# A change to a kernel

A Trainium2 kernel in Tile for eight cores. Each change is traced through the code before it is run; then its result is given, and at the end why.

## The inputs

From the reference program:

~~~python
kernel_name = 'mk_perceiver_d1_seqx_r4_ab7ae9'
~~~

The reference program's inputs, by name, type and shape, before any split over the cores:

~~~text
x: bfloat16 [1, 128, 256]
ctx_1024: bfloat16 [1, 12544, 256]
L0_xattn_W: bfloat16 [256, 256]
L0_xattn_b: bfloat16 [256]
L0_attn_proj_w: bfloat16 [256, 768]
L0_attn_proj_b: bfloat16 [768]
L0_attn_filter_time: bfloat16 [2, 1, 512, 256]
L0_ffn_norm_g: bfloat16 [256]
L0_ffn_norm_b: bfloat16 [256]
L0_ffn_slot_g: bfloat16 [256]
L0_ffn_slot_b: bfloat16 [256]
L0_ffn_scale: bfloat16 [1]
L0_ffn_slot_embeds: bfloat16 [16, 64, 256]
L0_ffn_Wg: bfloat16 [16, 256, 512]
L0_ffn_bg: bfloat16 [16, 512]
L0_ffn_Wu: bfloat16 [16, 256, 512]
L0_ffn_bu: bfloat16 [16, 512]
L0_ffn_Wd: bfloat16 [16, 512, 256]
L0_ffn_bd: bfloat16 [16, 256]
~~~

## The kernel

This version passes the check below.

~~~python
import numpy as np
import ml_dtypes
import concourse.bass as bass
from concourse import masks, mybir
BF = mybir.dt.bfloat16
F32 = mybir.dt.float32
AF = mybir.ActivationFunctionType
OP = mybir.AluOpType
AX = mybir.AxisListType
ALL = ("core_a", "core_b", "hbm")
EPS = 1e-5
KP = 112
GROUPS = ((4, 3), (4, 3))
def input_shard_spec():
    return {
        "ctx_1024": (None, ALL, None),
        "L0_attn_filter_time": (None, None, None, ALL),
        "L0_ffn_slot_embeds": (ALL, None, None),
        "L0_ffn_Wg": (ALL, None, None),
        "L0_ffn_bg": (ALL, None),
        "L0_ffn_Wu": (ALL, None, None),
        "L0_ffn_bu": (ALL, None),
        "L0_ffn_Wd": (ALL, None, None),
        "L0_ffn_bd": (ALL, None),
    }
def _constants():
    l = np.arange(128)
    th = np.pi * np.outer(l, 2 * l + 1) / 256.0
    fwd = np.concatenate([np.cos(th), -np.sin(th), np.sin(th)], 1)
    inv = np.concatenate([np.cos(th).T, -np.sin(th).T], 1) / 128.0
    sel = (l[:, None] % 16 == np.arange(16)[None, :]).astype(np.float64)
    pick8 = np.zeros((8, 512))
    for k in range(8):
        pick8[k, 64 * k : 64 * k + 64] = 1
    pick2 = np.zeros((8, 128))
    pick2[0, :64] = 1
    pick2[1, 64:] = 1
    a = np.concatenate([fwd, inv, sel], 1)
    b = np.concatenate([pick8, pick2], 1)
    return a.astype(ml_dtypes.bfloat16), b.astype(ml_dtypes.bfloat16)
def kernel(tc, ins, outs):
    nc = tc.nc
    out = outs[0]
    ctxd = ins["ctx_1024"]
    ca, cb = _constants()
    ctab = nc.inline_tensor(ca, name="ctab")
    btab = nc.inline_tensor(cb, name="btab")
    E = mybir.EngineType
    with (
        tc.sbuf_pool(name="sb", bufs=1) as sb,
        tc.psum_pool(name="pt", bufs=2) as pt,
        tc.psum_pool(name="pss", bufs=4) as pss,
        tc.psum_pool(name="po", bufs=2) as po,
    ):
        cnt = [0]
        def S(shape, dt=BF, nm="t"):
            cnt[0] += 1
            return sb.tile(shape, dt, name=f"{nm}{cnt[0]}")
        def PT():
            return pt.tile([128, 512], F32, name="ptb")
        def PS():
            return pss.tile([128, 512], F32, name="psb")
        def PO():
            return po.tile([128, 512], F32, name="pob")
        mm = nc.tensor.matmul
        V = nc.vector
        A = nc.scalar
        gmx = S([128, 8], F32, "gmx")
        orecv = S([128, 257], BF, "orecv")
        x1 = S([128, 256], BF, "x1")
        hyr = S([128, 8, 32], BF, "hyr")
        cst = S([128, 8, 2], F32, "cst")
        etr = S([128, 8, 128], BF, "etr")
        eor = [S([128, 8, 128], BF, "eor") for _ in range(2)]
        with (
            tc.collective(
                replica_groups=[list(range(8))],
                shared_outs=[gmx[:], orecv[:], x1[:], hyr[:], cst[:], etr[:], eor[0][:], eor[1][:]],
                sems=8,
            ) as cc,
            tc.manual_schedule(engines={E.PE, E.DVE, E.Activation, E.SP}),
        ):
            sems = list(cc.sems)
            def send(k, dst, src, **pat):
                inc = cc.remote_dma_broadcast_einops(dst, src, remote_sem=sems[k], **pat)
                cc.wait_inc(sems[k], inc, acquire=[dst])
            x = S([128, 256], BF, "x")
            nc.sync.dma_start(out=x[:], in_=ins["x"][0])
            W = S([128, 2, 256], BF, "W")
            A.dma_start(out=W[:], in_=ins["L0_xattn_W"][:].rearrange("(h p) d -> p h d", p=128))
            ident32 = S([128, 128], F32, "id32")
            masks.make_identity(nc, ident32[:])
            zt = S([128, 512], BF, "zt")
            V.memset(zt[:], 0.0)
            xb = S([128, 2], BF, "xb")
            with nc.allow_non_contiguous_dma(reason="per-channel vectors, one element per partition"):
                nc.gpsimd.dma_start(out=xb[:], in_=ins["L0_xattn_b"][:].rearrange("(h p) -> p h", p=128))
            ctx = []
            csrc = ctxd[0].rearrange("(p j) d -> p j d", p=KP)
            j0 = 0
            for ci, n in enumerate(GROUPS[0] + GROUPS[1]):
                t = S([KP, n, 258], BF, "ctx")
                eng = nc.sync if ci % 2 == 0 else A
                eng.dma_start(out=t[:, :, 0:256], in_=csrc[:, j0 : j0 + n, :])
                nc.gpsimd.memset(t[:, :, 256:258], 1.0)
                ctx.append((t, n))
                j0 += n
            A.preload_act_table_set("natural_log_exp_and_others")
            pid = nc.gpsimd.partition_id()
            wp = S([128, 2, 3, 32], BF, "wp")
            for h in range(2):
                nc.gpsimd.dma_start(
                    out=wp[:, h, :, :],
                    in_=ins["L0_attn_proj_w"].rearrange("(h p) (t c) -> h p t c", p=128, t=3)[h, :, :, bass.ds(pid * 32, 32)],
                )
            pb = S([1, 3, 32], BF, "pb")
            nc.gpsimd.dma_start(
                out=pb[:], in_=ins["L0_attn_proj_b"][:].unsqueeze(0).rearrange("a (t c) -> a t c", t=3)[:, :, bass.ds(pid * 32, 32)]
            )
            xr = S([16, 256], BF, "xr")
            nc.gpsimd.dma_start(out=xr[:], in_=ins["x"][0][bass.ds(pid * 16, 16), :])
            C = S([128, 656], BF, "C")
            nc.sync.dma_start(out=C[:], in_=ctab[:, :])
            fwd = C[:, 0:256]
            sin = C[:, 256:384]
            inv = C[:, 384:640]
            sel = C[:, 640:656]
            filt = S([128, 2, 32], BF, "filt")
            nc.sync.dma_start(out=filt[:], in_=ins["L0_attn_filter_time"][:, 0, 0:128, :].rearrange("s l c -> l s c"))
            se = S([128, 256], BF, "se")
            nc.sync.dma_start(out=se[:], in_=ins["L0_ffn_slot_embeds"][:].rearrange("e s d -> (e s) d"))
            vcols = S([128, 8], BF, "vcols")
            scol = S([128, 1], BF, "scol")
            with nc.allow_non_contiguous_dma(reason="per-channel vectors, one element per partition"):
                for i, nm in enumerate(("L0_ffn_norm_g", "L0_ffn_norm_b", "L0_ffn_slot_g", "L0_ffn_slot_b")):
                    nc.sync.dma_start(out=vcols[:, 2 * i : 2 * i + 2], in_=ins[nm][:].rearrange("(h p) -> p h", p=128))
                nc.sync.dma_start(out=scol[:], in_=ins["L0_ffn_scale"][:].unsqueeze(0).partition_broadcast(128))
            B = S([8, 640], BF, "B")
            pick8 = B[:, 0:512]
            pick2 = B[:, 512:640]
            nc.sync.dma_start(out=B[:], in_=btab[:, :])
            bgt = S([8, 128], BF, "bg")
            nc.sync.dma_start(out=bgt[:], in_=ins["L0_ffn_bg"][:].rearrange("e (c f) -> (e c) f", f=128))
            but = S([8, 128], BF, "bu")
            nc.sync.dma_start(out=but[:], in_=ins["L0_ffn_bu"][:].rearrange("e (c f) -> (e c) f", f=128))
            bdt = S([2, 256], BF, "bd")
            nc.sync.dma_start(out=bdt[:], in_=ins["L0_ffn_bd"][:, :])
            Wg = S([128, 2, 2, 512], BF, "Wg")
            Wu = S([128, 2, 2, 512], BF, "Wu")
            Wd = S([128, 2, 4, 256], BF, "Wd")
            for e in range(2):
                nc.sync.dma_start(out=Wg[:, e], in_=ins["L0_ffn_Wg"][e].rearrange("(h p) f -> p h f", p=128))
            for e in range(2):
                nc.sync.dma_start(out=Wu[:, e], in_=ins["L0_ffn_Wu"][e].rearrange("(h p) f -> p h f", p=128))
            for e in range(2):
                nc.sync.dma_start(out=Wd[:, e], in_=ins["L0_ffn_Wd"][e].rearrange("(c p) o -> p c o", p=128))
            def ln_stats(src, n, eps, mulv):
                st = S([n, 6], F32, "st")
                V.bn_stats(out=st[:], in_=src)
                mv = S([n, 2], F32, "mv")
                V.bn_aggr(out=mv[:], in_=st[:])
                lg = S([n, 1], F32, "lg")
                A.activation(out=lg[:], in_=mv[:, 1:2], func=AF.Ln, bias=eps[0:n, :], scale=mulv)
                rs = S([n, 1], F32, "rs")
                A.activation(out=rs[:], in_=lg[:], func=AF.Exp, scale=-0.5)
                return mv, rs
            def normalize(dst, src, mv, rs):
                V.tensor_scalar(out=dst, in0=src, scalar1=mv[:, 0:1], scalar2=rs[:, 0:1], op0=OP.subtract, op1=OP.mult)
            def transposed(src):
                p = PT()
                pb_ = p[:].bitcast(BF)
                for h in range(2):
                    nc.tensor.transpose(out=pb_[:, h * 128 : h * 128 + 128], in_=src[:, h * 128 : h * 128 + 128], identity=ident[:])
                return pb_
            def spin(n):
                p = PO()
                for _ in range(n):
                    mm(p[:], lhsT=zt[:, 0:128], rhs=zt[:], start=True, stop=True)
            ident = S([128, 128], BF, "ident")
            o256 = S([128, 128], BF, "o256")
            V.memset(o256[:], 1.0 / 256)
            V.tensor_copy(out=ident[:], in_=ident32[:])
            eps1 = S([128, 1], F32, "eps1")
            V.memset(eps1[:], EPS)
            eps2 = S([128, 1], F32, "eps2")
            V.memset(eps2[:], EPS * EPS)
            on1 = S([128, 128], BF, "on1")
            V.memset(on1[:], 1.0)
            spin(5)
            mv, rs = ln_stats(x[:], 128, eps1, 1.0)
            xn = S([128, 256], BF, "xn")
            normalize(xn[:], x[:], mv, rs)
            Msb = S([128, 2, 2, 128], BF, "M")
            for h1 in range(2):
                mps = PS()
                for h in range(2):
                    mm(mps[:, 0:256], lhsT=W[:, h, h1 * 128 : h1 * 128 + 128], rhs=W[:, h, :], start=h == 0, stop=h == 1)
                A.copy(out=Msb[:, h1], in_=mps[:, 0:256].rearrange("d (p e) -> d e p", e=2))
            bwp = PO()
            for e in range(2):
                for h in range(2):
                    mm(bwp[:, e : e + 1], lhsT=W[:, h, :].rearrange("k (p e) -> k e p", e=2)[:, e, :], rhs=xb[:, h : h + 1], start=h == 0, stop=h == 1)
            bw = S([128, 2], F32, "bw")
            def ctx_t(i, copy):
                t, n = ctx[i]
                tp = PT()
                for j in range(n):
                    nc.tensor.transpose(out=tp[:, j * KP : (j + 1) * KP], in_=t[:, j, 0:256].bitcast(F32), identity=ident32[0:KP, 0:KP])
                cT = S([128, n * KP], F32, "cT")
                copy(out=cT[:], in_=tp[:, 0 : n * KP])
                return cT[:].bitcast(BF).rearrange("p (k e) -> p e k", e=2)
            xtp = transposed(xn)
            xnT = S([128, 2, 128], BF, "xnT")
            V.tensor_copy(out=xnT[:], in_=xtp[:, 0:256])
            c0 = ctx_t(0, A.copy)
            V.tensor_copy(out=bw[:], in_=bwp[:, 0:2])
            qps = PO()
            for e in range(2):
                for h in range(2):
                    mm(qps[:, e * 128 : e * 128 + 128], lhsT=Msb[:, h, e, :], rhs=xnT[:, h, :], start=h == 0, stop=h == 1)
            qT = S([128, 2, 128], BF, "qT")
            V.tensor_scalar(out=qT[:, 0], in0=qps[:, 0:128], scalar1=bw[:, 0:1], scalar2=None, op0=OP.add)
            V.tensor_scalar(out=qT[:, 1], in0=qps[:, 128:256], scalar1=bw[:, 1:2], scalar2=None, op0=OP.add)
            c1 = ctx_t(1, V.tensor_copy)
            nm = S([128, 2], F32, "nm")
            mx = S([128, 4], F32, "mx")
            def score(i, cTb):
                n = ctx[i][1]
                sp = PS()
                for e in range(2):
                    mm(sp[:, 0 : n * KP], lhsT=qT[:, e, :], rhs=cTb[:, e, :], start=e == 0, stop=e == 1)
                return sp
            def rowmax(i, sp):
                V.reduce_max(out=mx[:, i : i + 1], in_=sp[:, 0 : ctx[i][1] * KP], axis=AX.X)
            def probs(i, sp):
                n = ctx[i][1]
                P = S([128, n * KP], BF, "P")
                A.activation(out=P[:], in_=sp[:, 0 : n * KP], func=AF.Exp, bias=nm[:, i // 2 : i // 2 + 1], scale=1.0)
                return P
            def p_t(i, P, copy):
                n = ctx[i][1]
                pp = PT()
                ppb = pp[:].bitcast(BF)
                for j in range(n):
                    nc.tensor.transpose(out=ppb[0:KP, j * 128 : j * 128 + 128], in_=P[:, j * KP : (j + 1) * KP], identity=ident[:])
                PTs = S([KP, n * 128], BF, "PT")
                copy(out=PTs[:], in_=ppb[0:KP, 0 : n * 128])
                return PTs
            def pv(i, PTs, o):
                t, n = ctx[i]
                for j in range(n):
                    mm(o[:, 0:257], lhsT=PTs[:, j * 128 : j * 128 + 128], rhs=t[:, j, 0:257], start=i % 2 == 0 and j == 0, stop=i % 2 == 1 and j == n - 1)
            s0 = score(0, c0)
            rowmax(0, s0)
            c2 = ctx_t(2, A.copy)
            s1 = score(1, c1)
            rowmax(1, s1)
            V.tensor_reduce(out=nm[:, 0:1], in_=mx[:, 0:2], axis=AX.X, op=OP.max, negate=True)
            c3 = ctx_t(3, V.tensor_copy)
            P0 = probs(0, s0)
            s2 = score(2, c2)
            rowmax(2, s2)
            P1 = probs(1, s1)
            s3 = score(3, c3)
            T0 = p_t(0, P0, V.tensor_copy)
            rowmax(3, s3)
            V.tensor_reduce(out=nm[:, 1:2], in_=mx[:, 2:4], axis=AX.X, op=OP.max, negate=True)
            nml = S([128, 1], F32, "nml")
            V.tensor_reduce(out=nml[:], in_=nm[:], axis=AX.X, op=OP.min)
            send(0, gmx[:], nml[:], repeat="R p c -> S p (R c)")
            OA = PO()
            pv(0, T0, OA)
            T1 = p_t(1, P1, V.tensor_copy)
            P2 = probs(2, s2)
            pv(1, T1, OA)
            T2 = p_t(2, P2, V.tensor_copy)
            P3 = probs(3, s3)
            OB = PO()
            pv(2, T2, OB)
            T3 = p_t(3, P3, V.tensor_copy)
            pv(3, T3, OB)
            ng = S([128, 1], F32, "ng")
            V.tensor_reduce(out=ng[:], in_=gmx[:], axis=AX.X, op=OP.min)
            eg = S([128, 2], F32, "eg")
            A.activation(out=eg[:], in_=nm[:], func=AF.Exp, bias=ng[:], scale=-1.0)
            otmp = S([128, 257], F32, "otmp")
            A.activation(out=otmp[:], in_=OA[:, 0:257], func=AF.Copy, scale=eg[:, 0:1])
            osend = S([128, 257], BF, "osend")
            V.scalar_tensor_tensor(out=osend[:], in0=OB[:, 0:257], scalar=eg[:, 1:2], in1=otmp[:], op0=OP.mult, op1=OP.add)
            send(1, orecv[:], osend[:], rearrange="R (S p) f -> S (R p) f")
            fps = PO()
            for k, lh in enumerate((fwd[:, 0:128], sin, fwd[:, 128:256], fwd[:, 0:128])):
                mm(fps[:, k * 64 : k * 64 + 64], lhsT=lh, rhs=filt[:].rearrange("p s c -> p (s c)"), start=True, stop=True)
            wmp = PO()
            for h in range(2):
                mm(wmp[:, 0:96], lhsT=o256[:], rhs=wp[:, h].rearrange("p t c -> p (t c)"), start=h == 0, stop=h == 1)
            F4 = S([128, 4, 2, 32], F32, "F4")
            A.copy(out=F4[:], in_=fps[:, 0:256])
            w2 = S([128, 2, 96], BF, "w2")
            V.tensor_tensor(out=w2[:], in0=wp[:].rearrange("p h t c -> p h (t c)"), in1=wmp[:, 0:96].unsqueeze(1).to_broadcast([128, 2, 96]), op=OP.subtract)
            mvs, rss = ln_stats(se[:], 128, eps1, 1.0)
            sn = S([128, 256], BF, "sn")
            normalize(sn[:], se[:], mvs, rss)
            stp = transposed(sn)
            gps = PS()
            ups = PS()
            mm(gps[:], lhsT=bgt[:], rhs=pick8, start=True, stop=False, skip_group_check=True)
            rps = PS()
            mm(rps[0:16, 0:257], lhsT=sel, rhs=orecv[:], start=True, stop=True)
            rz = S([16, 1], F32, "rz")
            V.reciprocal(out=rz[:], in_=rps[0:16, 256:257])
            x1s = S([16, 256], BF, "x1s")
            V.scalar_tensor_tensor(out=x1s[:], in0=rps[0:16, 0:256], scalar=rz[:], in1=xr[:], op0=OP.mult, op1=OP.add)
            send(2, x1[:], x1s[:], repeat="R p f -> S (R p) f")
            cols = S([128, 8], F32, "cols")
            V.tensor_copy(out=cols[:], in_=vcols[:])
            sc32 = S([128, 1], F32, "sc32")
            V.tensor_copy(out=sc32[:], in_=scol[:])
            sgs = S([128, 4], F32, "sgs")
            V.tensor_scalar(out=sgs[:], in0=cols[:, 4:8], scalar1=sc32[:], scalar2=None, op0=OP.mult)
            seP = S([128, 2, 128], BF, "seP")
            seG = S([128, 2, 128], BF, "seG")
            for h in range(2):
                V.tensor_scalar(
                    out=seP[:, h], in0=stp[:, h * 128 : h * 128 + 128], scalar1=sgs[:, h : h + 1], scalar2=sgs[:, 2 + h : 3 + h], op0=OP.mult, op1=OP.add
                )
                A.activation(out=seG[:, h], in_=seP[:, h], func=AF.Copy, scale=cols[:, h : h + 1])
            pbp = PO()
            mm(pbp[:, 0:96], lhsT=on1[0:1, :], rhs=pb[:].rearrange("a t c -> a (t c)"), start=True, stop=True)
            pbB = S([128, 96], F32, "pbB")
            A.copy(out=pbB[:], in_=pbp[:, 0:96])
            mm(ups[:], lhsT=but[:], rhs=pick8, start=True, stop=False, skip_group_check=True)
            xp = transposed(x1)
            x1T = S([128, 2, 128], BF, "x1T")
            A.copy(out=x1T[:], in_=xp[:, 0:256])
            mv, rs = ln_stats(x1[:], 128, eps1, 1.0)
            pps = PO()
            for h in range(2):
                mm(pps[:, 0:96], lhsT=x1T[:, h, :], rhs=w2[:, h], start=h == 0, stop=h == 1)
            v = S([128, 32], BF, "v0")
            V.scalar_tensor_tensor(out=v[:], in0=pps[:, 0:32], scalar=rs[:], in1=pbB[:, 0:32], op0=OP.mult, op1=OP.add)
            pg = S([128, 64], F32, "pg")
            V.scalar_tensor_tensor(out=pg[:], in0=pps[:, 32:96], scalar=rs[:], in1=pbB[:, 32:96], op0=OP.mult, op1=OP.add)
            for s in range(2):
                vp = PT()
                for q in range(2):
                    mm(vp[:, q * 32 : q * 32 + 32], lhsT=fwd[:, q * 128 : q * 128 + 128], rhs=v[:], start=True, stop=True)
                pr = S([128, 2, 2, 32], BF, "pr")
                V.tensor_tensor(
                    out=pr[:],
                    in0=vp[:, 0:64].rearrange("p (b c) -> p b c", b=2).unsqueeze(1).to_broadcast([128, 2, 2, 32]),
                    in1=F4[:, :, s, :].rearrange("p (a b) c -> p a b c", a=2),
                    op=OP.mult,
                )
                yp = PO()
                for q in range(4):
                    mm(yp[:, 0:32], lhsT=inv[:, (q // 2) * 128 : (q // 2) * 128 + 128], rhs=pr[:, q // 2, q % 2, :], start=q == 0, stop=q == 3)
                v = S([128, 32], BF, "v")
                V.tensor_tensor(out=v[:], in0=yp[:, 0:32], in1=pg[:, s * 32 : s * 32 + 32], op=OP.mult)
            send(3, hyr[:], v[:], repeat="R p f -> S p R f")
            lns = PS()
            for h in range(2):
                mm(lns[:, 0:128], lhsT=vcols[:, 2 + h : 3 + h].to_broadcast([128, 128]), rhs=seP[:, h], start=h == 0, stop=False)
            for dst, w in ((gps, Wg), (ups, Wu)):
                for e in range(2):
                    for c in range(4):
                        k = e * 4 + c
                        for h in range(2):
                            mm(
                                dst[:, k * 64 : k * 64 + 64],
                                lhsT=w[:, e, h, c * 128 : c * 128 + 128],
                                rhs=vcols[:, 2 + h : 3 + h].to_broadcast([128, 64]),
                                start=False,
                                stop=False,
                                skip_group_check=True,
                            )
            x2 = S([128, 256], BF, "x2")
            V.tensor_tensor(out=x2[:], in0=x1[:], in1=hyr[:].rearrange("p r c -> p (r c)"), op=OP.add)
            mv, rs = ln_stats(x2[:], 128, eps2, 1.0 + EPS)
            gn = S([128, 256], BF, "gn")
            normalize(gn[:], x2[:], mv, rs)
            gtp = transposed(gn)
            gT = S([128, 2, 128], BF, "gT")
            V.tensor_copy(out=gT[:], in_=gtp[:, 0:256])
            lsn = PS()
            for h in range(2):
                mm(lsn[:, 0:128], lhsT=seG[:, h], rhs=gT[:, h], start=h == 0, stop=h == 1)
            for h in range(2):
                mm(lns[:, 0:128], lhsT=gT[:, h], rhs=seG[:, h], start=False, stop=h == 1)
            ndm = S([128, 1], F32, "ndm")
            V.tensor_reduce(out=ndm[:], in_=lsn[:, 0:128], axis=AX.X, op=OP.max, negate=True)
            D = S([128, 128], BF, "D")
            A.activation(out=D[:], in_=lsn[:, 0:128], func=AF.Exp, bias=ndm[:], scale=1.0)
            cs = S([128, 2], F32, "cs")
            V.tensor_reduce(out=cs[:, 0:1], in_=lns[:, 0:128], axis=AX.X, op=OP.max, negate=True)
            Ew = S([128, 128], BF, "Ew")
            A.activation(out=Ew[:], in_=lns[:, 0:128], func=AF.Exp, bias=cs[:, 0:1], scale=1.0, accum_out=cs[:, 1:2])
            send(4, cst[:], cs[:], repeat="R p f -> S p R f")
            gw = S([128, 1], F32, "gw")
            A.activation(out=gw[:], in_=cs[:, 1:2], func=AF.Gelu)
            dtp = PT()
            dtb = dtp[:].bitcast(BF)
            nc.tensor.transpose(out=dtb[:, 0:128], in_=D[:], identity=ident[:])
            dT = S([128, 128], BF, "dT")
            V.tensor_copy(out=dT[:], in_=dtb[:, 0:128])
            zp = PO()
            mm(zp[:, 0:128], lhsT=on1[:], rhs=dT[:], start=True, stop=True)
            slp = PT()
            for h in range(2):
                mm(slp[:, h * 128 : h * 128 + 128], lhsT=gn[:, h * 128 : h * 128 + 128], rhs=dT[:], start=True, stop=True)
            rz2 = S([128, 128], F32, "rz2")
            V.reciprocal(out=rz2[:], in_=zp[:, 0:128])
            sT = S([128, 2, 128], BF, "sT")
            for h in range(2):
                V.scalar_tensor_tensor(out=sT[:, h], in0=slp[:, h * 128 : h * 128 + 128], scalar=cols[:, h : h + 1], in1=rz2[:], op0=OP.mult, op1=OP.mult)
            def proj(dst, w, e, h):
                for c in range(4):
                    k = e * 4 + c
                    mm(
                        dst[:, k * 64 : k * 64 + 64],
                        lhsT=w[:, e, h, c * 128 : c * 128 + 128],
                        rhs=sT[:, h, e * 64 : e * 64 + 64],
                        start=False,
                        stop=h == 1,
                        skip_group_check=True,
                    )
            proj(gps, Wg, 0, 0)
            proj(gps, Wg, 1, 0)
            proj(gps, Wg, 0, 1)
            proj(gps, Wg, 1, 1)
            for e in range(2):
                for h in range(2):
                    proj(ups, Wu, e, h)
            ngc = S([128, 1], F32, "ngc")
            V.tensor_reduce(out=ngc[:], in_=cst[:, :, 0], axis=AX.X, op=OP.min)
            dlt = S([128, 9], F32, "dlt")
            V.tensor_scalar(out=dlt[:, 0:8], in0=cst[:, :, 0], scalar1=ngc[:], scalar2=None, op0=OP.subtract)
            V.tensor_scalar(out=dlt[:, 8:9], in0=cs[:, 0:1], scalar1=ngc[:], scalar2=None, op0=OP.subtract)
            th = S([128, 9], F32, "th")
            A.activation(out=th[:], in_=dlt[:], func=AF.Tanh, scale=0.5)
            th1 = S([128, 9], F32, "th1")
            V.tensor_scalar(out=th1[:], in0=th[:], scalar1=0.5, scalar2=0.5, op0=OP.mult, op1=OP.add)
            rth = S([128, 9], F32, "rth")
            V.reciprocal(out=rth[:], in_=th1[:])
            ex = S([128, 9], F32, "ex")
            V.tensor_scalar(out=ex[:], in0=rth[:], scalar1=-1.0, scalar2=None, op0=OP.add)
            wz = S([128, 8], F32, "wz")
            V.tensor_tensor(out=wz[:], in0=ex[:, 0:8], in1=cst[:, :, 1], op=OP.mult)
            zz = S([128, 1], F32, "zz")
            V.reduce_sum(out=zz[:], in_=wz[:], axis=AX.X)
            rzz = S([128, 1], F32, "rzz")
            V.reciprocal(out=rzz[:], in_=zz[:])
            cg = S([128, 128], BF, "cg")
            V.tensor_scalar(out=cg[:], in0=ident[:], scalar1=ex[:, 8:9], scalar2=rzz[:], op0=OP.mult, op1=OP.mult)
            ga = S([128, 512], BF, "ga")
            hh = S([128, 512], BF, "hh")
            for e in range(2):
                A.activation(out=ga[:, e * 256 : e * 256 + 256], in_=gps[:, e * 256 : e * 256 + 256], func=AF.Gelu)
            for e in range(2):
                V.tensor_tensor(out=hh[:, e * 256 : e * 256 + 256], in0=ups[:, e * 256 : e * 256 + 256], in1=ga[:, e * 256 : e * 256 + 256], op=OP.mult)
            etp = PS()
            mm(etp[:, 0:128], lhsT=Ew[:], rhs=cg[:], start=True, stop=True)
            eT = S([128, 128], BF, "eT")
            A.copy(out=eT[:], in_=etp[:, 0:128])
            send(5, etr[:], eT[:], repeat="R p f -> S p R f")
            dps = [PO(), PO()]
            for q in range(2):
                mm(dps[q][:, 0:128], lhsT=pick2[0:2, :], rhs=bdt[:, q * 128 : q * 128 + 128], start=True, stop=False, skip_group_check=True)
            for e, q in ((0, 0), (1, 0), (0, 1), (1, 1)):
                for c in range(4):
                    k = e * 4 + c
                    mm(
                        dps[q][e * 64 : e * 64 + 64, 0:128],
                        lhsT=hh[:, k * 64 : k * 64 + 64],
                        rhs=Wd[:, e, c, q * 128 : q * 128 + 128],
                        start=False,
                        stop=c == 3,
                        skip_group_check=True,
                    )
                if e == 1:
                    eo = S([128, 128], BF, "eo")
                    V.tensor_copy(out=eo[:], in_=dps[q][:, 0:128])
                    send(6 + q, eor[q][:], eo[:], repeat="R p f -> S p R f")
            fin = S([128, 256], BF, "fin")
            for q in range(2):
                fp = PT()
                for k in range(8):
                    mm(fp[:, 0:128], lhsT=etr[:, k, :], rhs=eor[q][:, k, :], start=k == 0, stop=k == 7)
                osl = slice(q * 128, q * 128 + 128)
                V.tensor_tensor(out=fin[:, osl], in0=fp[:, 0:128], in1=x2[:, osl], op=OP.add)
            nc.sync.dma_start(out=out[0], in_=fin[:])
~~~

## The check

Each version is built for the chip and then run in the instruction-level simulator with its race detector on. The run must end, and the outputs must be finite and agree with the reference within bounds. A version can fail by a data race, a semaphore race, a deadlock, NaN or inf, wrong values, a read of memory that it has not written, or a refusal by the build. The simulator fills memory that was never written with NaN and refuses most reads of bytes that still belong to an earlier tile. Tile gives a tile its slot at its first write; tiles of one tag take their slots in the order in which the code first writes them, while other ready work may be reordered; a deadlock over slots is found when the kernel is built. The race detector takes semaphore waits and drains, with what follows from them, as order. Queue order serves between TensorE's matmuls and transposes, except in the row-tile case below; on another engine it does not order a compute instruction's write after an earlier compute instruction's read, whatever the distance. It also counts as data races, when nothing orders them, two engines on one PSUM bank and 32-partition quadrant, reads included; two matmuls from different row tiles of one tiling mode into one bank and quadrant; and two Pool instructions in which different Q7 cores both read or both write the same 16 partitions, the cores being counted from each operand's start partition. A wait on an engine's compute instruction covers its earlier compute instructions. Most reads of SBUF or PSUM bytes last written under another tensor's name are refused, padding included.

## Change 1, to the kernel above

~~~diff
--- before.py
+++ after.py
@@ -88,24 +88,26 @@
             nc.sync.dma_start(out=x[:], in_=ins["x"][0])
             W = S([128, 2, 256], BF, "W")
             A.dma_start(out=W[:], in_=ins["L0_xattn_W"][:].rearrange("(h p) d -> p h d", p=128))
+            xb = S([128, 2], BF, "xb")
+            with nc.allow_non_contiguous_dma(reason="per-channel vectors, one element per partition"):
+                A.dma_start(out=xb[:], in_=ins["L0_xattn_b"][:].rearrange("(h p) -> p h", p=128))
+            A.preload_act_table_set("natural_log_exp_and_others")
             ident32 = S([128, 128], F32, "id32")
             masks.make_identity(nc, ident32[:])
             zt = S([128, 512], BF, "zt")
             V.memset(zt[:], 0.0)
-            xb = S([128, 2], BF, "xb")
-            with nc.allow_non_contiguous_dma(reason="per-channel vectors, one element per partition"):
-                nc.gpsimd.dma_start(out=xb[:], in_=ins["L0_xattn_b"][:].rearrange("(h p) -> p h", p=128))
             ctx = []
             csrc = ctxd[0].rearrange("(p j) d -> p j d", p=KP)
             j0 = 0
+            se = S([128, 256], BF, "se")
             for ci, n in enumerate(GROUPS[0] + GROUPS[1]):
                 t = S([KP, n, 258], BF, "ctx")
-                eng = nc.sync if ci % 2 == 0 else A
-                eng.dma_start(out=t[:, :, 0:256], in_=csrc[:, j0 : j0 + n, :])
+                nc.sync.dma_start(out=t[:, :, 0:256], in_=csrc[:, j0 : j0 + n, :])
                 nc.gpsimd.memset(t[:, :, 256:258], 1.0)
                 ctx.append((t, n))
                 j0 += n
-            A.preload_act_table_set("natural_log_exp_and_others")
+                if ci == 1:
+                    nc.sync.dma_start(out=se[:], in_=ins["L0_ffn_slot_embeds"][:].rearrange("e s d -> (e s) d"))
             pid = nc.gpsimd.partition_id()
             wp = S([128, 2, 3, 32], BF, "wp")
             for h in range(2):
@@ -127,8 +129,6 @@
             sel = C[:, 640:656]
             filt = S([128, 2, 32], BF, "filt")
             nc.sync.dma_start(out=filt[:], in_=ins["L0_attn_filter_time"][:, 0, 0:128, :].rearrange("s l c -> l s c"))
-            se = S([128, 256], BF, "se")
-            nc.sync.dma_start(out=se[:], in_=ins["L0_ffn_slot_embeds"][:].rearrange("e s d -> (e s) d"))
             vcols = S([128, 8], BF, "vcols")
             scol = S([128, 1], BF, "scol")
             with nc.allow_non_contiguous_dma(reason="per-channel vectors, one element per partition"):
@@ -177,29 +177,27 @@
                 for _ in range(n):
                     mm(p[:], lhsT=zt[:, 0:128], rhs=zt[:], start=True, stop=True)
             ident = S([128, 128], BF, "ident")
-            o256 = S([128, 128], BF, "o256")
-            V.memset(o256[:], 1.0 / 256)
-            V.tensor_copy(out=ident[:], in_=ident32[:])
             eps1 = S([128, 1], F32, "eps1")
             V.memset(eps1[:], EPS)
             eps2 = S([128, 1], F32, "eps2")
             V.memset(eps2[:], EPS * EPS)
             on1 = S([128, 128], BF, "on1")
             V.memset(on1[:], 1.0)
-            spin(5)
+            o256 = S([128, 128], BF, "o256")
+            V.memset(o256[:], 1.0 / 256)
+            spin(6)
             mv, rs = ln_stats(x[:], 128, eps1, 1.0)
+            V.tensor_copy(out=ident[:], in_=ident32[:])
+            Msb = S([128, 2, 2, 128], BF, "M")
+            mps = [PS(), PS()]
+            for h1 in range(2):
+                for h in range(2):
+                    mm(mps[h1][:, 0:256], lhsT=W[:, h, h1 * 128 : h1 * 128 + 128], rhs=W[:, h, :], start=h == 0, stop=h == 1)
+            A.copy(out=Msb[:, 0], in_=mps[0][:, 0:256].rearrange("d (p e) -> d e p", e=2))
             xn = S([128, 256], BF, "xn")
             normalize(xn[:], x[:], mv, rs)
-            Msb = S([128, 2, 2, 128], BF, "M")
-            for h1 in range(2):
-                mps = PS()
-                for h in range(2):
-                    mm(mps[:, 0:256], lhsT=W[:, h, h1 * 128 : h1 * 128 + 128], rhs=W[:, h, :], start=h == 0, stop=h == 1)
-                A.copy(out=Msb[:, h1], in_=mps[:, 0:256].rearrange("d (p e) -> d e p", e=2))
+            V.tensor_copy(out=Msb[:, 1], in_=mps[1][:, 0:256].rearrange("d (p e) -> d e p", e=2))
             bwp = PO()
-            for e in range(2):
-                for h in range(2):
-                    mm(bwp[:, e : e + 1], lhsT=W[:, h, :].rearrange("k (p e) -> k e p", e=2)[:, e, :], rhs=xb[:, h : h + 1], start=h == 0, stop=h == 1)
             bw = S([128, 2], F32, "bw")
             def ctx_t(i, copy):
                 t, n = ctx[i]
@@ -213,14 +211,21 @@
             xnT = S([128, 2, 128], BF, "xnT")
             V.tensor_copy(out=xnT[:], in_=xtp[:, 0:256])
             c0 = ctx_t(0, A.copy)
+            for e in range(2):
+                for h in range(2):
+                    mm(bwp[:, e : e + 1], lhsT=W[:, h, :].rearrange("k (p e) -> k e p", e=2)[:, e, :], rhs=xb[:, h : h + 1], start=h == 0, stop=h == 1)
             V.tensor_copy(out=bw[:], in_=bwp[:, 0:2])
             qps = PO()
             for e in range(2):
                 for h in range(2):
                     mm(qps[:, e * 128 : e * 128 + 128], lhsT=Msb[:, h, e, :], rhs=xnT[:, h, :], start=h == 0, stop=h == 1)
+            sst = S([128, 6], F32, "sst")
+            V.bn_stats(out=sst[:], in_=se[:])
+            smv = S([128, 2], F32, "smv")
+            V.bn_aggr(out=smv[:], in_=sst[:])
             qT = S([128, 2, 128], BF, "qT")
             V.tensor_scalar(out=qT[:, 0], in0=qps[:, 0:128], scalar1=bw[:, 0:1], scalar2=None, op0=OP.add)
-            V.tensor_scalar(out=qT[:, 1], in0=qps[:, 128:256], scalar1=bw[:, 1:2], scalar2=None, op0=OP.add)
+            A.activation(out=qT[:, 1], in_=qps[:, 128:256], func=AF.Identity, bias=bw[:, 1:2], scale=1.0)
             c1 = ctx_t(1, V.tensor_copy)
             nm = S([128, 2], F32, "nm")
             mx = S([128, 4], F32, "mx")
@@ -281,6 +286,12 @@
             pv(3, T3, OB)
             ng = S([128, 1], F32, "ng")
             V.tensor_reduce(out=ng[:], in_=gmx[:], axis=AX.X, op=OP.min)
+            cols = S([128, 8], F32, "cols")
+            V.tensor_copy(out=cols[:], in_=vcols[:])
+            sc32 = S([128, 1], F32, "sc32")
+            V.tensor_copy(out=sc32[:], in_=scol[:])
+            sgs = S([128, 4], F32, "sgs")
+            V.tensor_scalar(out=sgs[:], in0=cols[:, 4:8], scalar1=sc32[:], scalar2=None, op0=OP.mult)
             eg = S([128, 2], F32, "eg")
             A.activation(out=eg[:], in_=nm[:], func=AF.Exp, bias=ng[:], scale=-1.0)
             otmp = S([128, 257], F32, "otmp")
@@ -298,26 +309,28 @@
             A.copy(out=F4[:], in_=fps[:, 0:256])
             w2 = S([128, 2, 96], BF, "w2")
             V.tensor_tensor(out=w2[:], in0=wp[:].rearrange("p h t c -> p h (t c)"), in1=wmp[:, 0:96].unsqueeze(1).to_broadcast([128, 2, 96]), op=OP.subtract)
-            mvs, rss = ln_stats(se[:], 128, eps1, 1.0)
+            slg = S([128, 1], F32, "slg")
+            A.activation(out=slg[:], in_=smv[:, 1:2], func=AF.Ln, bias=eps1[:], scale=1.0)
+            srs = S([128, 1], F32, "srs")
+            A.activation(out=srs[:], in_=slg[:], func=AF.Exp, scale=-0.5)
             sn = S([128, 256], BF, "sn")
-            normalize(sn[:], se[:], mvs, rss)
-            stp = transposed(sn)
+            normalize(sn[:], se[:], smv, srs)
+            pbp = PO()
+            mm(pbp[:, 0:96], lhsT=on1[0:1, :], rhs=pb[:].rearrange("a t c -> a (t c)"), start=True, stop=True)
+            pbB = S([128, 96], F32, "pbB")
+            A.copy(out=pbB[:], in_=pbp[:, 0:96])
             gps = PS()
             ups = PS()
             mm(gps[:], lhsT=bgt[:], rhs=pick8, start=True, stop=False, skip_group_check=True)
             rps = PS()
             mm(rps[0:16, 0:257], lhsT=sel, rhs=orecv[:], start=True, stop=True)
+            stp = transposed(sn)
+            mm(ups[:], lhsT=but[:], rhs=pick8, start=True, stop=False, skip_group_check=True)
             rz = S([16, 1], F32, "rz")
             V.reciprocal(out=rz[:], in_=rps[0:16, 256:257])
             x1s = S([16, 256], BF, "x1s")
             V.scalar_tensor_tensor(out=x1s[:], in0=rps[0:16, 0:256], scalar=rz[:], in1=xr[:], op0=OP.mult, op1=OP.add)
             send(2, x1[:], x1s[:], repeat="R p f -> S (R p) f")
-            cols = S([128, 8], F32, "cols")
-            V.tensor_copy(out=cols[:], in_=vcols[:])
-            sc32 = S([128, 1], F32, "sc32")
-            V.tensor_copy(out=sc32[:], in_=scol[:])
-            sgs = S([128, 4], F32, "sgs")
-            V.tensor_scalar(out=sgs[:], in0=cols[:, 4:8], scalar1=sc32[:], scalar2=None, op0=OP.mult)
             seP = S([128, 2, 128], BF, "seP")
             seG = S([128, 2, 128], BF, "seG")
             for h in range(2):
@@ -325,11 +338,6 @@
                     out=seP[:, h], in0=stp[:, h * 128 : h * 128 + 128], scalar1=sgs[:, h : h + 1], scalar2=sgs[:, 2 + h : 3 + h], op0=OP.mult, op1=OP.add
                 )
                 A.activation(out=seG[:, h], in_=seP[:, h], func=AF.Copy, scale=cols[:, h : h + 1])
-            pbp = PO()
-            mm(pbp[:, 0:96], lhsT=on1[0:1, :], rhs=pb[:].rearrange("a t c -> a (t c)"), start=True, stop=True)
-            pbB = S([128, 96], F32, "pbB")
-            A.copy(out=pbB[:], in_=pbp[:, 0:96])
-            mm(ups[:], lhsT=but[:], rhs=pick8, start=True, stop=False, skip_group_check=True)
             xp = transposed(x1)
             x1T = S([128, 2, 128], BF, "x1T")
             A.copy(out=x1T[:], in_=xp[:, 0:256])
@@ -390,7 +398,8 @@
             ndm = S([128, 1], F32, "ndm")
             V.tensor_reduce(out=ndm[:], in_=lsn[:, 0:128], axis=AX.X, op=OP.max, negate=True)
             D = S([128, 128], BF, "D")
-            A.activation(out=D[:], in_=lsn[:, 0:128], func=AF.Exp, bias=ndm[:], scale=1.0)
+            dz = S([128, 1], F32, "dz")
+            A.activation(out=D[:], in_=lsn[:, 0:128], func=AF.Exp, bias=ndm[:], scale=1.0, accum_out=dz[:])
             cs = S([128, 2], F32, "cs")
             V.tensor_reduce(out=cs[:, 0:1], in_=lns[:, 0:128], axis=AX.X, op=OP.max, negate=True)
             Ew = S([128, 128], BF, "Ew")
@@ -401,15 +410,20 @@
             dtp = PT()
             dtb = dtp[:].bitcast(BF)
             nc.tensor.transpose(out=dtb[:, 0:128], in_=D[:], identity=ident[:])
+            rdz = S([128, 1], F32, "rdz")
+            V.reciprocal(out=rdz[:], in_=dz[:])
             dT = S([128, 128], BF, "dT")
             V.tensor_copy(out=dT[:], in_=dtb[:, 0:128])
+            dg = S([128, 128], BF, "dg")
+            V.tensor_scalar(out=dg[:], in0=ident[:], scalar1=rdz[:], scalar2=None, op0=OP.mult)
+            slp = PT()
             zp = PO()
-            mm(zp[:, 0:128], lhsT=on1[:], rhs=dT[:], start=True, stop=True)
-            slp = PT()
             for h in range(2):
                 mm(slp[:, h * 128 : h * 128 + 128], lhsT=gn[:, h * 128 : h * 128 + 128], rhs=dT[:], start=True, stop=True)
+                if h == 0:
+                    mm(zp[:, 0:128], lhsT=on1[:], rhs=dg[:], start=True, stop=True)
             rz2 = S([128, 128], F32, "rz2")
-            V.reciprocal(out=rz2[:], in_=zp[:, 0:128])
+            V.tensor_copy(out=rz2[:], in_=zp[:, 0:128])
             sT = S([128, 2, 128], BF, "sT")
             for h in range(2):
                 V.scalar_tensor_tensor(out=sT[:, h], in0=slp[:, h * 128 : h * 128 + 128], scalar=cols[:, h : h + 1], in1=rz2[:], op0=OP.mult, op1=OP.mult)
@@ -431,33 +445,37 @@
             for e in range(2):
                 for h in range(2):
                     proj(ups, Wu, e, h)
-            ngc = S([128, 1], F32, "ngc")
-            V.tensor_reduce(out=ngc[:], in_=cst[:, :, 0], axis=AX.X, op=OP.min)
+            G = nc.gpsimd
+            ngc = S([128, 8], F32, "ngc")
+            G.tensor_tensor(out=ngc[:, 0:4], in0=cst[:, 0:4, 0], in1=cst[:, 4:8, 0], op=OP.min)
+            G.tensor_tensor(out=ngc[:, 4:6], in0=ngc[:, 0:2], in1=ngc[:, 2:4], op=OP.min)
+            G.tensor_tensor(out=ngc[:, 6:7], in0=ngc[:, 4:5], in1=ngc[:, 5:6], op=OP.min)
             dlt = S([128, 9], F32, "dlt")
-            V.tensor_scalar(out=dlt[:, 0:8], in0=cst[:, :, 0], scalar1=ngc[:], scalar2=None, op0=OP.subtract)
-            V.tensor_scalar(out=dlt[:, 8:9], in0=cs[:, 0:1], scalar1=ngc[:], scalar2=None, op0=OP.subtract)
+            G.tensor_scalar(out=dlt[:, 0:8], in0=cst[:, :, 0], scalar1=ngc[:, 6:7], scalar2=0.5, op0=OP.subtract, op1=OP.mult)
+            G.tensor_scalar(out=dlt[:, 8:9], in0=cs[:, 0:1], scalar1=ngc[:, 6:7], scalar2=0.5, op0=OP.subtract, op1=OP.mult)
             th = S([128, 9], F32, "th")
-            A.activation(out=th[:], in_=dlt[:], func=AF.Tanh, scale=0.5)
+            A.activation(out=th[:], in_=dlt[:], func=AF.Tanh)
             th1 = S([128, 9], F32, "th1")
-            V.tensor_scalar(out=th1[:], in0=th[:], scalar1=0.5, scalar2=0.5, op0=OP.mult, op1=OP.add)
+            G.tensor_scalar(out=th1[:], in0=th[:], scalar1=0.5, scalar2=0.5, op0=OP.mult, op1=OP.add)
             rth = S([128, 9], F32, "rth")
             V.reciprocal(out=rth[:], in_=th1[:])
             ex = S([128, 9], F32, "ex")
-            V.tensor_scalar(out=ex[:], in0=rth[:], scalar1=-1.0, scalar2=None, op0=OP.add)
+            G.tensor_scalar(out=ex[:], in0=rth[:], scalar1=-1.0, scalar2=None, op0=OP.add)
             wz = S([128, 8], F32, "wz")
-            V.tensor_tensor(out=wz[:], in0=ex[:, 0:8], in1=cst[:, :, 1], op=OP.mult)
-            zz = S([128, 1], F32, "zz")
-            V.reduce_sum(out=zz[:], in_=wz[:], axis=AX.X)
+            G.tensor_tensor(out=wz[:], in0=ex[:, 0:8], in1=cst[:, :, 1], op=OP.mult)
+            G.tensor_tensor(out=wz[:, 0:4], in0=wz[:, 0:4], in1=wz[:, 4:8], op=OP.add)
+            G.tensor_tensor(out=wz[:, 0:2], in0=wz[:, 0:2], in1=wz[:, 2:4], op=OP.add)
+            G.tensor_tensor(out=wz[:, 0:1], in0=wz[:, 0:1], in1=wz[:, 1:2], op=OP.add)
+            ga = S([128, 512], BF, "ga")
+            hh = S([128, 512], BF, "hh")
+            for e in range(2):
+                A.activation(out=ga[:, e * 256 : e * 256 + 256], in_=gps[:, e * 256 : e * 256 + 256], func=AF.Gelu)
+            for e in range(2):
+                V.tensor_tensor(out=hh[:, e * 256 : e * 256 + 256], in0=ups[:, e * 256 : e * 256 + 256], in1=ga[:, e * 256 : e * 256 + 256], op=OP.mult)
             rzz = S([128, 1], F32, "rzz")
-            V.reciprocal(out=rzz[:], in_=zz[:])
+            V.reciprocal(out=rzz[:], in_=wz[:, 0:1])
             cg = S([128, 128], BF, "cg")
             V.tensor_scalar(out=cg[:], in0=ident[:], scalar1=ex[:, 8:9], scalar2=rzz[:], op0=OP.mult, op1=OP.mult)
-            ga = S([128, 512], BF, "ga")
-            hh = S([128, 512], BF, "hh")
-            for e in range(2):
-                A.activation(out=ga[:, e * 256 : e * 256 + 256], in_=gps[:, e * 256 : e * 256 + 256], func=AF.Gelu)
-            for e in range(2):
-                V.tensor_tensor(out=hh[:, e * 256 : e * 256 + 256], in0=ups[:, e * 256 : e * 256 + 256], in1=ga[:, e * 256 : e * 256 + 256], op=OP.mult)
             etp = PS()
             mm(etp[:, 0:128], lhsT=Ew[:], rhs=cg[:], start=True, stop=True)
             eT = S([128, 128], BF, "eT")
~~~

### Trace

1. The hunks, in the diff's order.
 a. `xb` load moves from the Pool queue to ACT; the table preload moves up; all ctx loads go on SP; the `se` load moves up to `ci == 1`.
 b. The old `se` load goes.
 c. `o256` and `ident` move; `spin(6)`; `mps` becomes two live `psb` tiles; `Msb[:, 1]` is copied by V.
 d. The `bwp` matmuls move after `c0`; new `sst`, `smv`; `qT[:, 1]` is written by ACT with `Identity`.
 e. `cols`, `sc32`, `sgs` move up after `ng`.
 f. `ln_stats(se)` is split into `slg`, `srs`; `pbp` moves up (tag `pob`); `stp` (`ptb`) now follows `rps`, and the first write of `ups` (`psb`) moves up to directly after `stp`.
 g. `dz` is the accumulator of `D`; `rdz`, `dg`; `zp` becomes `on1.T @ dg`; `slp` is first written before `zp`.
 h. The cst softmax arithmetic moves to Pool with pairwise trees; `ga`/`hh` move ahead of `rzz`/`cg`.

2. Loads. `xb` is [128, 2] bf16, source and destination the same dtype, so no cast is involved; the Trainium skill's DMA page ties cast and accumulate to GpSimd and lets ACT issue plain copies. Its reader is the `bwp` matmul, later than before. `se` is a new tile allocated before the loop and loaded once, at `ci == 1`; its first reader is `V.bn_stats(out=sst[:], in_=se[:])`. `j0` runs 0, 4, 7, 11, ending at 14, unchanged, with 14·112 rows per core covered. All writers come before their readers.

3. Is `ident` written before the transposes? `V.tensor_copy(out=ident[:], in_=ident32[:])` is on V after `bn_aggr` and before `normalize(xn...)`. `transposed(xn)` reads both. `eps1` is memset before `ln_stats(x)`. `o256` is read only at `wmp`. Closed.

4. `psb` slots (4). First writes: mps0, mps1, s0, s1, s2, s3, gps, rps, ups, lns, lsn, etp. s2 needs mps0 back: its reader is the ACT copy of `Msb[:, 0]`, which sits after `lg`, `rs` on ACT and needs only PE. s3 needs mps1 back: reader `V.tensor_copy(out=Msb[:, 1]...)`, after `xn` on V. V's `xn` waits for ACT's `rs`, which waits only for V's `mv`. No cycle. gps, rps, ups, lns then take the scores' slots, freed by `probs`. lsn needs a slot back: rps's readers, `rz` and `x1s`, are on V long before, with no dependence on lsn. etp needs lns or lsn, both finished at `ndm`, `D`, `cs`, `Ew`. Does moving the first write of `ups` up to directly after `stp` hurt? At most gps, ups, lns and lsn are live at once. It does not.

5. `pob` slots (2). First writes: spin, bwp, qps, OA, OB, fps, wmp, pbp, pps, yp, yp, zp, dps0, dps1. qps takes spin's slot. OA needs bwp back: `V.tensor_copy(out=bw[:]...)`, directly after the matmuls. OB needs qps back: both `qT` writes. fps needs OA back (`otmp`), wmp needs OB back (`osend`). pbp needs fps back: ACT runs `A.copy(out=F4[:]...)` before `slg`, `srs`, `pbB`, so it does not stand behind `pbB`. pps needs wmp back, read by `w2` on V ahead of `sn`. zp follows the two yp tiles, whose readers are `v`. dps0 and dps1 need yp and zp back; zp's reader is now the `rz2` copy. No cycle.

6. `ptb` slots (2). After T3: stp, xp, vp, vp, gtp, dtp, slp, fp, fp. stp needs T2's bank, copied earlier. vp needs stp back: `seP` on V after `x1s`, whose `rps` matmul precedes stp on PE. dtp's reader is `dT`; slp's are the `sT` operations. Closed.

7. Does the ACT/V split on qps collide? V reads `qps[:, 0:128]`, ACT reads `qps[:, 128:256]`: one bank, all four quadrants, two engines. The bank rule counts reads against reads. Tile, however, serialises any same-bank pair of two engines within a tensor, and both accesses are to the one tile `qps`, outside any critical section. ACT therefore waits for V's read. `bw[:, 1:2]` as bias is fp32 [128, 1], written by V earlier. Table question: the Trainium skill's ScalarE page lists identity among the 1-ULP functions and says copy/identity-like fillers are in every set; the back end also places loads. The values equal `qps + bw`. Closed.

8. `Msb[:, 1]` on V: fp32 PSUM in, bf16 SBUF out, shape [128, 2, 128] on both sides. mps0 and mps1 are separate banks, so ACT and V do not share one. PE writes mps1 before V's read by dependency.

9. `smv`: `bn_stats` fills six values, `bn_aggr` two; `slg = Ln(var + eps)`, `srs = exp(-0.5·slg)`: identical to `ln_stats` with `mulv` 1.0. `normalize(sn, se, smv, srs)` on V waits for `srs`; ACT reaches it after `F4`, which needs `otmp`, not `sn`. `mvs` and `rss` have no reader left. `cols` and `sgs` wait for `vcols`, `scol` loads only; `sgs` is read by `seP` and `cols` by `seG` and `sT`, all later.

10. The `zp` rewrite. `lsn[slot, token]`, so `D` rows are slots and `dz[slot]` is the fp32 token sum. Formerly `zp[m, n] = Σ_k dT[k, n]`, the sum for slot n, then inverted. Now `dg[k, n] = δ(k,n)·rdz[n]`, so `zp[m, n] = rdz[n]`, copied to `rz2`. Same quantity. Rounding `rdz` to bf16 in `dg` costs about 2^-9 relative, on a result stored as bf16 in `sT` anyway. V order is `rdz`, `dT`, `dg`; PE order slp h=0, zp, slp h=1. PE needs `dT` then `dg`; no loop. slp's two halves are each start/stop complete, so the second `start` clearing bits loses nothing.

11. Pool tree values. `ngc` 0:4 = min(k, k+4); 4:6 = min(0:2, 2:4); 6:7 = min(4, 5): the min over 8. Column 7 is neither written nor read. `dlt = (c − min)·0.5`, then `Tanh` with the default scale: same as before. `ex = 1/(0.5·th+0.5) − 1 = e^{-d}`. wz folds 8→4→2→1 and `rzz` inverts `wz[:, 0:1]`. With d ≥ 0, th1 is at least 0.5; the core at the minimum has ex = 1, so the sum is positive.

12. Pool hazards. Every operand is SBUF, fp32, starting at partition 0 over 128 rows, so core k meets only partitions 16k to 16k+15 in each instruction; no cross-core pair arises. In-place question: `wz[:, 0:4]` overwrites its own input elementwise at the same addresses. Does the next instruction's write to `wz[:, 0:2]` race with the prior read? It also reads the prior output, so Tile's read-after-write wait on that instruction covers the earlier read too. The same holds for `wz[:, 0:1]`. `ngc` columns are disjoint, and each step reads the last. `ex` is read by Pool and V only after its write. `cst` is acquired by send 4's `wait_inc(..., acquire=[dst])`, so Pool's first read of `cst` depends on it; `cs` comes from V and ACT.

13. Does the engine ping-pong close a loop? Pool `dlt` → ACT `th` → Pool `th1` → V `rth` → Pool `ex`, `wz` → V `rzz`, `cg` → PE `etp`. ACT has `gw`, `th`, `ga`, `eT`; V has `sT`, `rth`, `hh`, `rzz`, `cg`, then `eo`. PE's `proj` needs only `sT`, ahead of `rth`. `ga` needs `proj`. Send 5 needs `eT`, later than every Pool step here. Pool is outside `manual_schedule`, but these are data dependences all running forward. gps is read by ACT and ups by V, separate banks.

14. Weighing. SBUF grows by only a few hundred bytes per partition. No fault was met. The riskiest new access is the ACT read of `qps[:, 128:256]` beside V's read of the same bank, closed by Tile's same-bank ordering on the one tile `qps`; next is Pool's in-place `wz`, closed by its read-after-write chain. The forecast is a pass.

Verdict before the run: it passes the check (chance of passing: 87 in 100).

### Result

The version was refused by the build.

~~~text
AssertionError: tensor_tensor on nc.gpsimd: min with in0 dt.float32, in1 dt.float32 and out dt.float32 has no Pool-engine datapath: with a floating-point out the Pool engine runs only pow, or add, subtract and mult on floating-point inputs (neuron-cc: NCC_IBIR766 "the Pool engine only supports pow/add/subtract/mult for float TensorTensor", or NCC_IXCG966 / NCC_IXCG083 when in0 is a 32- or 64-bit integer); use nc.vector.tensor_tensor
~~~

## Trying a fix

The build refuses a `tensor_tensor` on `nc.gpsimd` with op min, where in0, in1 and out are all float32: for a floating-point output Pool runs only pow, add, subtract and mult. The change sets this off with `G.tensor_tensor(out=ngc[:, 0:4], ...)`; the two lines under it, over `ngc[:, 0:2]` and `ngc[:, 4:5]`, use the same op. A repair has to supply the minimum of the eight values `cst[:, :, 0]` without a Pool `tensor_tensor` min. One `V.tensor_reduce` along X, as in the passing kernel, gives it, and `ngc` needs one column again. The other Pool `tensor_tensor` lines use mult or add, which the message lists, so the rest of the arithmetic, from `dlt` to the `wz` tree, stays on Pool as the change intended.

~~~diff
--- before.py
+++ after.py
@@ -447,11 +447,9 @@
                     proj(ups, Wu, e, h)
             G = nc.gpsimd
-            ngc = S([128, 8], F32, "ngc")
-            G.tensor_tensor(out=ngc[:, 0:4], in0=cst[:, 0:4, 0], in1=cst[:, 4:8, 0], op=OP.min)
-            G.tensor_tensor(out=ngc[:, 4:6], in0=ngc[:, 0:2], in1=ngc[:, 2:4], op=OP.min)
-            G.tensor_tensor(out=ngc[:, 6:7], in0=ngc[:, 4:5], in1=ngc[:, 5:6], op=OP.min)
+            ngc = S([128, 1], F32, "ngc")
+            V.tensor_reduce(out=ngc[:], in_=cst[:, :, 0], axis=AX.X, op=OP.min)
             dlt = S([128, 9], F32, "dlt")
-            G.tensor_scalar(out=dlt[:, 0:8], in0=cst[:, :, 0], scalar1=ngc[:, 6:7], scalar2=0.5, op0=OP.subtract, op1=OP.mult)
-            G.tensor_scalar(out=dlt[:, 8:9], in0=cs[:, 0:1], scalar1=ngc[:, 6:7], scalar2=0.5, op0=OP.subtract, op1=OP.mult)
+            G.tensor_scalar(out=dlt[:, 0:8], in0=cst[:, :, 0], scalar1=ngc[:], scalar2=0.5, op0=OP.subtract, op1=OP.mult)
+            G.tensor_scalar(out=dlt[:, 8:9], in0=cs[:, 0:1], scalar1=ngc[:], scalar2=0.5, op0=OP.subtract, op1=OP.mult)
             th = S([128, 9], F32, "th")
             A.activation(out=th[:], in_=dlt[:], func=AF.Tanh)
~~~

No min is left on Pool, and the reduce is the passing kernel's own line in its old place on V, after `sT`. It waits for `cst`, whose send needs only `cs`, written earlier, so no loop forms; Pool's `dlt` gains one wait on V. `ngc` shrinks by seven columns. The remaining risk is a second fault behind the refusal, in the Pool `tensor_scalar` forms, the in-place `wz` tree or the ACT `Identity`. A pass is likely. Chance of passing: 85 in 100.

The patched version passed the check.

The build now accepts the version and the check passes, so the Pool `tensor_scalar` lines and the in-place `wz` tree pass as well; the patched version was not run on a chip. The patch cures the fault and gives up only the minimum on Pool. The try's "from `dlt` to the `wz` tree, stays on Pool" is loose: between them `th` is on ACT and `rth` on V. No other printed line needs mending.

## Why change 1 failed

The deciding rule is a limit of the engine, stated by the build's own message: an operation that VectorE performs on float32 tiles need not exist on Pool. The kernel before the change took this minimum with `V.tensor_reduce`, and its softmax arithmetic used no Pool instruction, so the rule had nothing to refuse.

On a chip. The build refuses this version, so no program exists and nothing reaches a chip.

The trace in hindsight. Steps 11 and 12 visited the lines and missed the fault. Step 11 checked the tree as arithmetic ("the min over 8"), and step 12 checked memory, dtype and partitions ("Every operand is SBUF, fp32"). Neither asked whether the Pool engine has `min` as a float `tensor_tensor` operation; that was assumed. The print shows `G = nc.gpsimd`, `F32` tiles and `op=OP.min`, and that the previous version ran the minimum, the subtractions and the sum on `V`. Each operation moved to another engine needed its own legality check, and without a source for `min` on Pool the point should have been left open, with a lower chance. Step 4's conclusion on the `psb` slots holds, as the patched version passes.

To carry over. When elementwise work moves from VectorE to the Pool engine, check each `op=` together with its dtypes: by the message, a Pool `tensor_tensor` with a floating-point output takes pow, or add, subtract and mult on floating-point inputs, and not `min`.
